# A change to a kernel

A Trainium2 kernel in raw Bass. Each change is traced through the code before it is run; then its result is given, and at the end why.

## The inputs

From the reference program:

~~~python
kernel_name = 'mk_adaln_attn_ffn_d1_seqx_r8_1b65b6'
~~~

The reference program's inputs, by name, type and shape:

~~~text
x: float32 [4, 256, 128]
cond_1024: float32 [4, 128]
L0_cond_w_q: float32 [128, 128]
L0_cond_b_q: float32 [128]
L0_cond_w_k: float32 [128, 128]
L0_cond_b_k: float32 [128]
L0_cond_w_v: float32 [128, 128]
L0_cond_b_v: float32 [128]
L0_cond_w_o: float32 [128, 128]
L0_cond_b_o: float32 [128]
L0_cond_w_f1: float32 [128, 512]
L0_cond_b_f1: float32 [512]
L0_cond_w_f2: float32 [512, 128]
L0_cond_b_f2: float32 [128]
L0_cond_w_ada: float32 [128, 768]
L0_cond_b_ada: float32 [768]
L0_attn_W_dq: float32 [128, 32]
L0_attn_W_uq: float32 [32, 128]
L0_attn_W_dkv: float32 [128, 32]
L0_attn_W_uk: float32 [32, 128]
L0_attn_W_uv: float32 [32, 128]
L0_attn_W_o: float32 [128, 128]
L0_cond2_Wx: float32 [128, 512]
L0_cond2_Wh: float32 [128, 512]
L0_cond2_b: float32 [512]
L0_ffn_w1: float32 [128, 512]
L0_ffn_b1: float32 [512]
L0_ffn_w2: float32 [512, 128]
L0_ffn_b2: float32 [128]
~~~

## The kernel

This version passes the check below. Parts that the changes do not touch are left out, as marked.

~~~python
import math
from contextlib import ExitStack
import concourse.bass as bass
from concourse import mybir
ALU = mybir.AluOpType
ACT = mybir.ActivationFunctionType
AX = mybir.AxisListType
F32 = mybir.dt.float32
F16 = mybir.dt.float16
BF16 = mybir.dt.bfloat16
I32 = mybir.dt.int32
B, S, D, H = 4, 256, 128, 16
HD = D // H
FF = 512
P = 128
HALVES = S // P
TILES = B * HALVES
GROUP = 4
NG = H // GROUP
FC = FF // P
VP = 32
SIDE = TILES // 2
LN_EXP = "natural_log_exp_and_others"
TANH_EXP = "exp_and_others"
EPS = 1e-7
MAX_TANH_ARG = 1.0 - 1e-5
CLIP = math.atanh(0.9999899864196777)
LN_EPS = 1e-6
TINY = EPS * EPS
SERIES_TO = 0.25
def _beta(a, b):
    return math.exp(math.lgamma(a) + math.lgamma(b) - math.lgamma(a + b))
HEADS_UP = _beta(HD / 2, 0.5) / _beta(D / 2, 0.5)
SCALE = 1.0 / math.sqrt(HD)
MASKED = -1e30
QK_SCALE = 1024.0
SLOTS = 4
ROOT_BITS = float(0x5F1FFFF9)
ROOT_S = 0.375
ROOT_K = 0.703952253 * ROOT_S
ROOT_C = ROOT_K * 2.38924456
LN2 = math.log(2.0)
LN_BITS = LN2 / 2 ** 23
LN_FROM = -(127.0 - 0.0450466) * LN2
(X_SQ, ARG, IS_SMALL, LN_MINUS, LN_PLUS, N_SQ, ALPHA, V_FACTOR, ROOT, NEWTON, GUARDED) = range(11)
FRONT_COLS = 11
(A_IN, A_MOD, NORM_SQ, NORM_MOD, Y, Y_MOD, T1, T1_MOD, T2, T2_MOD, FACT, Y_FACTOR, XY, U_NORM, TANH_N, Y_SQ, X_WEIGHT,
 U_WEIGHT, DENOM, XSQ, RATIO, R_SQ, SMALL, SERIES, QUOT, LOG, EXPD, MEAN_SQ) = range(28)
SIDE_COLS = 28
STEPS = 32
CHUNKS = S // STEPS
GW = 4 * B
H_SCALE = 4096.0
W_SCALE = 16.0
A_SCALE = H_SCALE * W_SCALE
BF16_PARTS = 3
BIAS_ROWS = BF16_PARTS * 4
VW = HD + 1
def adaln_attention_lstm_ffn(nc, x, cond, w_q, b_q, w_k, b_k, w_v, b_v, w_o, b_o, w_f1, b_f1, w_f2, b_f2,
                             w_ada, b_ada, W_dq, W_uq, W_dkv, W_uk, W_uv, W_o, Wx, Wh, b_g, w1, b1, w2, b2, out):
    with ExitStack() as ctx:
        def sb(name, shape, dt=F32):
            return ctx.enter_context(nc.sbuf_tensor(name, shape, dt))
        def ps(name, shape, dt=F32):
            return ctx.enter_context(nc.psum_tensor(name, shape, dt))
        def sem(name):
            return ctx.enter_context(nc.semaphore(name))
        def flat(a):
            return a.rearrange("p t n -> p (t n)")
# ... lines 70 to 96 left out
        w_mla = sb("w_mla", [P, 3, D])
# ... lines 98 to 103 left out
        wox = sb("wox", [P, 4, D])
# ... lines 105 to 144 left out
        coT = sb("coT", [P, 2, B, STEPS])
        qz = sb("qz", [P, 2, B, GROUP, STEPS])
        kT = sb("kT", [P, B, S])
        vbd = sb("vbd", [P, B, CHUNKS, H, VW])
# ... lines 149 to 153 left out
        bg_parts = p_mla[0:1].rearrange("p a n -> p (a n)").bitcast(BF16)[:, 0:BIAS_ROWS * D].rearrange("p (r n) -> p r n", n=D)
        gates = sb("gates", [P, 2, 5 * B])
        pr = sb("pr", [P, 2, 2 * B])
        h_fac = sb("h_fac", [P, 2, B, 3])
        h_off = sb("h_off", [P, 2, B, 3], F16)
        h_low = sb("h_low", [P, 2, B, 3], F16)
        h0 = sb("h0", [P, B])
# ... lines 161 to 163 left out
        xT = flat(x_tm[:])
        oT = qS[:].rearrange("p g n -> p (g n)").bitcast(F32)[:, 0:B * S]
        bank = ps("bank", [P, 8, 512])
        ld_x = sem("ld_x")
# ... lines 168 to 218 left out
        log_out = sem("log_out")
        s_sq_in = sem("s_sq_in")
        s_sq_out = sem("s_sq_out")
        v_ready = sem("v_ready")
# ... lines 223 to 248 left out
        mqk_ready = sem("mqk_ready")
        mv_mm = sem("mv_mm")
        mv_ready = sem("mv_ready")
        ms_mm = sem("ms_mm")
# ... lines 253 to 258 left out
        mo_turned = sem("mo_turned")
        moT_ready = sem("moT_ready")
        h_ready = sem("h_ready")
        hb_ready = sem("hb_ready")
        hist_ready = sem("hist_ready")
        gates_mm = sem("gates_mm")
        gates_act = sem("gates_act")
        c_new = sem("c_new")
        th_act = sem("th_act")
        p_ready = sem("p_ready")
# ... lines 269 to 275 left out
        def doubled(a):
            return a.unsqueeze(2).to_broadcast([P, TILES * H, 2, HD])
        x_tiles = x.rearrange("b (h p) d -> p (b h) d", p=P)
        x_steps = x.rearrange("b (c t) d -> b t c d", t=STEPS)
        out_steps = out.rearrange("b (c t) d -> c t b d", t=STEPS)
        def row(a):
            return a.rearrange("(a n) -> a n", a=1)
        def spread(a, n=P):
            return row(a).partition_broadcast(n).rearrange("p a n -> p (a n)")
        def column(a, c):
            return a.rearrange("(c p) -> p c", c=c)
        UNITS = [(k, g, bp, jp) for k in range(HALVES) for g in range(NG) for bp in range(2) for jp in range(2)]
        PER_GROUP = 4
        PER_HALF = NG * PER_GROUP
        EVEN, ODD = (6, 0), (7, 1)
        def unit_count(c):
            return NG if c < 4 else 2 * NG
        def unit_base(c):
            return sum(unit_count(i) for i in range(c))
        def unit_of(c, u):
            if c < 4:
                return u, (0, 1, 2, 3), 3 + u % 2, u % 2
            gp, bp, odd = u // 4, u // 2 % 2, u % 2
            return 2 * gp + odd, (2 * bp, 2 * bp + 1), (3, 0)[bp] + odd, 2 * bp + odd
        def bank_free(c, u):
            m = unit_base(c) + u
            if c < 4 or (c == 4 and u < 2):
                return m - 1
            return m - 3 if c > 4 or u >= 4 else 0
        PAIR_EVERY = (7, 7, 7, 7, 5, 6, 6, 6)
        SCORES_FROM = 8
        def pair_from(c, q):
            return SCORES_FROM + PAIR_EVERY[c] * q
        def values_at(c, i):
            for q in range(unit_count(c) // 2):
                j = i - pair_from(c, q) - 8
                if c < 4 and 0 <= j < 2:
                    return 2 * q + j, 0, c + 1
                if c >= 4 and q % 2 and 0 <= j < 4:
                    cut = (c + 2) // 2
                    return 2 * (q // 2) + j // 2, (0, cut)[j % 2], (cut, c + 1)[j % 2]
        def values_end(c):
            return pair_from(c, unit_count(c) // 2 - 1) + (9 if c < 4 else 11)
        def chunk_span(c):
            return values_end(c) + 4
        INPUTS_AT = {STEPS - 4: (0, 2), STEPS - 3: (2, 4), STEPS - 2: (4, 6), STEPS - 1: (6, 9)}
        free_steps = [t for t in range(S) if t % STEPS not in INPUTS_AT]
        free_of = {t: i for i, t in enumerate(free_steps)}
        CHUNK_FROM = {1: 0, 2: 18, 3: 40, 4: 72, 5: 94, 6: 119, 7: 144}
        def attending(t):
            i = free_of.get(t)
            if i is not None:
                for c, i0 in CHUNK_FROM.items():
                    if 0 <= i - i0 < chunk_span(c):
                        yield c, i - i0
        VEC_AT = dict(second=0, joined=0, log1=12, log2=15, moved=25, v_ready=37, squared0=39, squared1=42, squared2=46, squared3=51,
                      f1_factor=60, fed=64, third=71, fourth=76)
        ACT_AT = dict(bent=11, log1=14, log2=23, moved=31, v_turned=35, up0=37, up1=40, up2=44, up=62, third=69, fourth=75)
        PE_AT = dict(projected=30, v_turned=33, up0=35, up1=38, up2=41, up3=47, normed=51)
        FFN_FROM = free_steps[CHUNK_FROM[7] + values_end(7)] + 3
        FFN_EVERY = 6
        PIECES = [(c, 0, P) for c in range(CHUNKS - 1)] + [(CHUNKS - 1, 0, P - VP), (CHUNKS - 1, P - VP, P)]
        LAST = len(PIECES) - 1
        FFN_STEPS = [FFN_FROM + FFN_EVERY * c for c in range(CHUNKS - 1)] + [S - VP // B]
        def feeding(t):
            for p, t0 in enumerate(FFN_STEPS):
                if 0 <= t - t0 < 6:
                    yield p, t - t0
        def until(chain, mark):
            for m in chain:
                if m == mark:
                    return
            assert mark == "end", mark
        class Pace:
            def __init__(self, chain, table, mark):
                self.chain, self.table, self.at = chain, table, table[mark]
            def go(self, t, most):
                for _ in range(most):
                    if t < self.at:
                        return
                    m = next(self.chain, "end")
                    if m is not None:
                        self.at = S if m == "end" else self.table[m]
        @block.sync
        def _(sp):
# ... lines 361 to 388 left out
            sp.dma_start(wf1[:], w_f1).then_inc(ld_cff, 16)
            sp.dma_start(bf1[:], column(b_f1, FC), allow_slow_non_contiguous=True).then_inc(ld_cff, 16)
            sp.dma_start(wf2[:], w_f2.rearrange("(c p) d -> p c d", p=P)).then_inc(ld_cff, 16)
            sp.dma_start(bf2[:], spread(b_f2)).then_inc(ld_cff, 16)
            sp.dma_start(w1s[:], w1).then_inc(ld_rnn, 16)
            sp.dma_start(b1s[:], column(b1, FC), allow_slow_non_contiguous=True).then_inc(ld_rnn, 16)
            sp.dma_start(w2s[:], w2.rearrange("(c p) d -> p c d", p=P)).then_inc(ld_rnn, 16)
            sp.dma_start(b2s[:], row(b2)).then_inc(ld_rnn, 16)
# ... lines 397 to 404 left out
        def _(pool):
# ... lines 406 to 410 left out
            pool.wait_ge(zeros, 1)
            nc.gpsimd.memset(vaug[:, :, :, HD:HD + 1], HEADS_UP).then_inc(zeros, 1)
            pool.wait_ge(consts, 2)
            nc.gpsimd.tensor_copy(identh[:], ident[:]).then_inc(consts, 1)
# ... lines 415 to 430 left out
            for i in range(BF16_PARTS):
                nc.gpsimd.affine_select(out=gate_cols[:], in_=gate_cols[:], compare_op=ALU.not_equal, fill=1.0, base=-4 * i,
                                        pattern=[[0, STEPS], [-1, 4], [0, B]], channel_multiplier=1).then_inc(masks, 1)
                pool.wait_ge(masks, 13 + i)
            pool.wait_ge(w_ready, 4)
            bias = bg[:].rearrange("a g n -> a (g n)")
            for i in range(BF16_PARTS):
                part = bg_parts[:, 4 * i:4 * i + 4, :].rearrange("a g n -> a (g n)")
                nc.gpsimd.tensor_copy(part, bias).then_inc(bias_part, 1)
                pool.wait_ge(bias_part, 2 * i + 1)
                if i < BF16_PARTS - 1:
                    nc.gpsimd.tensor_tensor(bias, bias, part, ALU.subtract).then_inc(bias_part, 1)
                    pool.wait_ge(bias_part, 2 * i + 2)
            pool.wait_ge(w_ready, 7)
            nc.gpsimd.tensor_tensor(whb[:], wh[:], wha[:], ALU.subtract).then_inc(w_ready, 1)
        @block.scalar
        def _(act):
# ... lines 448 to 450 left out
            def col(k):
                return small[:, k, :]
            def root(a, y):
                taken[0] += 1
                act.wait_ge(roots_in, taken[0])
                nc.scalar.activation(y, a, ACT.Ln).then_inc(act_ch, 1)
                taken[1] += 1
                act.wait_ge(act_ch, taken[1])
                nc.scalar.activation(y, y, ACT.Exp, scale=-0.5).then_inc(roots_out, 1)
            def squared(src):
                for k in range(2):
                    taken[2] += 1
                    act.wait_ge(sq_in, taken[2])
                    ts = slice(TILES // 2 * k, TILES // 2 * (k + 1))
                    nc.scalar.activation(flat(tb[:, ts]), flat(src[:, ts]), ACT.Square).then_inc(sq_out, 1)
# ... lines 466 to 486 left out
            act.wait_ge(w_mla_mm, 1)
            nc.scalar.activation(w_mla[:, 0, :], bank[:, 4, 0:D], ACT.Copy).then_inc(w_mla_ready, 1)
            nc.scalar.activation(w_mla[:, 1:3, :].rearrange("p a n -> p (a n)"), bank[:, 5, D:3 * D], ACT.Copy).then_inc(w_mla_ready, 1)
            act.wait_ge(ld_wx, 16 * 6)
            for w in (wx, bg):
# ... lines 492 to 500 left out
            act.wait_ge(wox_mm, 1)
            nc.scalar.activation(wox[:].rearrange("p g n -> p (g n)"), bank[:, 6, :], ACT.Copy).then_inc(wox_ready, 1)
            nc.scalar.preload_act_table_set(TANH_EXP)
            for g in range(NG):
                act.wait_ge(q_turned, g + 1)
                nc.scalar.activation(qS[:, g, :], bank[:, NG + g, :].bitcast(F16), ACT.Copy).then_inc(qT_ready, 1)
            def exps(first, last):
                for w in range(first, last):
                    act.wait_ge(score_mm, w + 1)
                    if w >= 6:
                        act.wait_ge(pv_mm, w // 2 - 2)
                    nc.scalar.activation(p_cond[w % 6], bank[:, 2 * (w % 2):2 * (w % 2) + 2, :].rearrange("p k n -> p (k n)"),
                                         ACT.Exp, scale=SCALE / QK_SCALE ** 2).then_inc(exp_done, 1)
            def o_copy(g):
                act.wait_ge(pv_mm, 2 * (NG + g + 1))
                nc.scalar.activation(oTs[:, 2 + g, :].rearrange("p (s b) -> p b s", b=B),
                                     bank[:, 4, :].rearrange("p (b s) -> p b s", b=B), ACT.Copy).then_inc(o_copied, 1)
            def side(k):
                base = (EVEN[k], ODD[k])
                ta_k, tb_k, v_k = (a[:, SIDE * k:SIDE * (k + 1)] for a in (ta, tb, v_tm))
                def sums(e, src, dst):
                    for i in range(SIDE):
                        act.wait_ge(s_sq_in, 5 * k + e + 1)
                        ins = nc.scalar.activation((condR if e in (1, 4) else junk)[:, i, :], src[:, i, :], ACT.Square, accum_out=sm[:, k, dst, i:i + 1])
                        if i == SIDE - 1:
                            ins.then_inc(s_sq_out, 1)
                        if i % 2:
                            yield
                def bent(n):
                    act.wait_ge(tanh_in, 2 * k + n + 1)
                    nc.scalar.activation(sm[:, k, TANH_N, :], sm[:, k, U_NORM, :], ACT.Tanh).then_inc(tanh_out, 1)
# ... lines 532 to 609 left out
            until(second, "first")
            def m_exp(c, u, part):
                m = unit_base(c) + u
                g, bs, at, _ = unit_of(c, u)
                n = STEPS * (c + 1)
                act.wait_ge(mx_ready, m + 1)
                if m >= 2:
                    act.wait_ge(mt_ready, 2 * m - 2)
                for i in range(len(bs) // 2 * part, len(bs) // 2 * (part + 1)):
                    ins = nc.scalar.activation(p_mla[:, m % 2, i * n:(i + 1) * n], bank[:, at, i * n:(i + 1) * n],
                                               ACT.Exp, bias=mx[:, m % 2, i:i + 1])
                ins.then_inc(mp_ready, 1)
            def attend(c, i):
                if i == 1:
                    act.wait_ge(co_turned, c + 1)
                    nc.scalar.activation(coT[:, c % 2].rearrange("p b t -> p t b"), bank[:, 2, 0:P].rearrange("p (t b) -> p t b", b=B),
                                         ACT.Copy).then_inc(coT_ready, 1)
                if i in (3, 4):
                    act.wait_ge(mqk_mm, c + 1)
                    if c >= 2:
                        act.wait_ge(ms_mm, unit_base(c - 1))
                    for j in (2 * (i - 3), 2 * (i - 3) + 1):
                        nc.scalar.activation(qz[:, c % 2, :, j, :], bank[:, 2, P:2 * P].rearrange("p (b t) -> p b t", b=B), ACT.Copy,
                                             scale=head_col[:, j:j + 1])
                if i == 5:
                    nc.scalar.activation(kT[:, :, STEPS * c:STEPS * c + STEPS], bank[:, 2, 2 * P:3 * P].rearrange("p (b t) -> p b t", b=B),
                                         ACT.Copy).then_inc(mqk_ready, 1)
                for q in range(unit_count(c) // 2):
                    j = i - pair_from(c, q) - 3
                    if 0 <= j < 4:
                        m_exp(c, 2 * q + j // 2, j % 2)
                if i == values_end(c) + 3:
                    act.wait_ge(mo_turned, c + 1)
                    nc.scalar.activation(oT[:, P * c:P * c + P].rearrange("p (t b) -> p b t", b=B),
                                         bank[:, 5, 2 * P:3 * P].rearrange("p (b t) -> p b t", b=B), ACT.Copy).then_inc(moT_ready, 1)
            for i in range(chunk_span(0)):
                attend(0, i)
# ... lines 647 to 649 left out
            def gelu(p):
                c, a, z = PIECES[p]
                act.wait_ge(ff_mm, p + 1)
                if 2 <= p < LAST:
                    act.wait_ge(y_mm, p - 1)
                for f in range(FC):
                    nc.scalar.activation(gel[:, c % 2, f, a:z], bank[:, c % 2, f * P + a:f * P + z], ACT.Gelu,
                                         scale=1.0 / H_SCALE, bias=b1s[:, f:f + 1]).then_inc(gel_ready, 1)
            rest = Pace(second, ACT_AT, "bent")
            for t in range(S):
                k = t % 2
                src = bank[:, 6 + (t // STEPS) % 2, (t % STEPS) * GW:(t % STEPS + 1) * GW]
                if t == 0:
                    act.wait_ge(c_new, 1)
                act.wait_ge(gates_mm, t + 1)
                nc.scalar.activation(gates[:, k, 0:GW], src, ACT.Tanh, scale=1.0 / A_SCALE).then_inc(gates_act, 1)
                act.wait_ge(c_new, t + 2)
                nc.scalar.activation(h_fac[:, k, :, 1], gates[:, 1 - k, 4 * B:5 * B], ACT.Tanh, scale=0.5).then_inc(th_act, 1)
                for c, i in attending(t):
                    attend(c, i)
# ... lines 670 to 675 left out
        def _(vec):
            counts = {}
            def go(ins, signal=None):
                s = dve if signal is None else signal
                ins.then_inc(s, 1)
                counts[id(s)] = counts.get(id(s), 0) + 1
                return s
            def done(s=dve):
                vec.wait_ge(s, counts[id(s)])
            def step(ins, signal=None):
                done(go(ins, signal))
            V = nc.vector
            def wide(a):
                return a.unsqueeze(2).to_broadcast([P, SIDE, D])
            def col(k):
                return small[:, k, :]
# ... lines 692 to 706 left out
            def rsqrt(a, y, t, asked_since=0):
                vec.wait_ge(roots_out, counts[id(roots_in)] - asked_since)
                step(V.tensor_tensor(t, y, y, ALU.mult))
                step(V.scalar_tensor_tensor(t, t, -0.5, a, ALU.mult, ALU.mult))
                step(V.scalar_tensor_tensor(y, t, 1.5, y, ALU.add, ALU.mult))
            def half(a, k):
                n = a.shape[1] // 2
                return a[:, n * k:n * (k + 1)]
# ... lines 715 to 764 left out
            def head_sums(t):
                vec.wait_ge(squares, t + 1)
                go(V.tensor_reduce(hn[:, :, t, :], q_sq[:, :, t], AX.X, ALU.add))
# ... lines 768 to 787 left out
            for a in (0, 1):
                V.scalar_tensor_tensor(q_f[:, a * n:a * n + n, :], q_f[:, a * n:a * n + n, :], QK_SCALE,
                                       hn_g[:, a * n:a * n + n].unsqueeze(2).to_broadcast([P, n, HD]), ALU.mult, ALU.mult).then_inc(qk_scaled, 1)
            vec.wait_ge(zeros, 2)
            V.tensor_tensor(vaug[:].rearrange("p t h v -> p (t h) v")[:, :, 0:HD], q_f[:, 2 * n:3 * n, :],
                            hn_g[:, 2 * n:3 * n].unsqueeze(2).to_broadcast([P, TILES * H, HD]), ALU.mult).then_inc(vaug_ready, 1)
            vec.wait_ge(qk_scaled, 2)
            vec.wait_ge(q_high, 1)
# ... lines 796 to 812 left out
            def side(k):
# ... lines 814 to 816 left out
                def at(name):
                    return sm[:, k, name, :]
                def cell(name, i):
                    return sm[:, k, name, i:i + 1]
                def on(ins):
                    go(ins, late)
                def root(a, y, wide=1):
                    def at(name):
                        return sm[:, k, name:name + wide, :].rearrange("p a n -> p (a n)")
# ... lines 826 to 849 left out
                def clip(e):
                    vec.wait_ge(s_sq_out, 5 * k + e + 1)
                    on(V.tensor_scalar(at(A_IN), at(NORM_SQ), TINY, None, ALU.max))
                    yield
                    yield from root(A_IN, FACT)
                    done(late)
                    on(V.tensor_scalar(at(FACT), at(FACT), CLIP, 1.0, ALU.mult, ALU.min))
                    yield
                def join(e, n, sources, square, part, results):
                    done(s_sq_in)
                    for i in range(2):
# ... lines 861 to 1037 left out
                for i in range(SIDE):
                    ins = V.scalar_tensor_tensor(v_k[:, i, :], ta_k[:, i, :], cell(FACT, i), adaR[:, 1, :], ALU.mult, ALU.add)
                    on(ins) if i < SIDE - 1 else go(ins, s_sq_in)
                    if i % 2:
                        yield
# ... lines 1043 to 1045 left out
                for i in range(2):
                    ins = V.tensor_tensor(v_k[:, 2 * i:2 * i + 2], v_k[:, 2 * i:2 * i + 2], wide(at(FACT))[:, 2 * i:2 * i + 2], ALU.mult)
                    on(ins) if i == 0 else go(ins, v_ready)
                    yield
                yield "v_ready"
# ... lines 1051 to 1063 left out
                for i in range(SIDE):
                    ins = V.scalar_tensor_tensor(ta_k[:, i, :], bank[:, base[1], i * P:(i + 1) * P], cell(FACT, i), bf2[:], ALU.mult, ALU.add)
                    on(ins) if i < SIDE - 1 else go(ins, s_sq_in)
                    if i % 2:
                        yield
# ... lines 1069 to 1072 left out
            def o_copy(g):
                vec.wait_ge(pv_mm, 2 * (g + 1))
                if g >= 2:
                    vec.wait_ge(o_turned, g - 1)
                V.tensor_copy(oTs[:, g % 2, :].rearrange("p (s b) -> p b s", b=B),
                              bank[:, 4 + g % 2, :].rearrange("p (b s) -> p b s", b=B)).then_inc(o_copied, 1)
# ... lines 1079 to 1094 left out
            go(V.memset(h_fac[:], 0.0))
            go(V.memset(h_off[:], 0.0))
            until(second, "first")
            def m_max(c, u):
                m = unit_base(c) + u
                g, bs, at, _ = unit_of(c, u)
                n = STEPS * (c + 1)
                vec.wait_ge(ms_mm, m + 1)
                if m >= 2:
                    vec.wait_ge(mp_ready, 2 * m - 2)
                V.tensor_reduce(mx[:, m % 2, 0:len(bs)], bank[:, at, 0:len(bs) * n].rearrange("p (b n) -> p b n", n=n), AX.X, ALU.max,
                                negate=True).then_inc(mx_ready, 1)
            def m_turn(c, u, part):
                m = unit_base(c) + u
                g, bs, _, to = unit_of(c, u)
                n = STEPS * (c + 1) * len(bs) // 2
                vec.wait_ge(mp_ready, 2 * m + part + 1)
                if NG * c + g >= 2:
                    vec.wait_ge(mpv_mm, NG * c + g - 1)
                V.transpose(pt_mla[:, to, n * part:n * (part + 1)], p_mla[:, m % 2, n * part:n * (part + 1)]).then_inc(mt_ready, 1)
            def attend(c, i):
                if i in (8, 9):
                    bs = slice(2 * (i - 8), 2 * (i - 8) + 2)
                    vec.wait_ge(mv_mm, c + 1)
                    V.tensor_tensor(vbd[:, bs, c, :, 0:HD], bank[:, 2, 256 * (i - 8):256 * (i - 8) + 256].rearrange("p (b h d) -> p b h d", b=2, d=HD),
                                    head_full[:].rearrange("p (h d) -> p h d", d=HD).unsqueeze(1).to_broadcast([P, 2, H, HD]),
                                    ALU.mult).then_inc(mv_ready, 1)
                for q in range(unit_count(c) // 2):
                    j = i - pair_from(c, q) - 2
                    if 0 <= j < 2:
                        m_max(c, 2 * q + j)
                    if 2 <= j < 6:
                        m_turn(c, 2 * q + (j - 2) // 2, j % 2)
                if i == values_end(c) + 1:
                    vec.wait_ge(mpv_mm, NG * (c + 1))
                    if c:
                        vec.wait_ge(mo_turned, c)
                    tr = bank[:, 5, 0:H * VW].rearrange("p (h v) -> p h v", v=VW)
                    go(V.reciprocal(rdm[:], tr[:, :, HD]), mr_ready)
                    done(mr_ready)
                    V.tensor_tensor(mo[:], tr[:, :, 0:HD], rdm[:].unsqueeze(2).to_broadcast([P, H, HD]), ALU.mult).then_inc(mo_normed, 1)
            for i in range(chunk_span(0)):
                attend(0, i)
            until(second, "second")
            step(V.memset(gates[:], 0.0), c_new)
            done()
            step(V.memset(h_off[:, :, :, 0], -1.0))
            def result(p):
                c, a, z = PIECES[p]
                vec.wait_ge(y_mm, p + 1)
                if 2 <= p < LAST:
                    vec.wait_ge(stored[c % 2], 16 * (c // 2))
                V.tensor_tensor(o_sb[a:z, c % 2, :], bank[a:z, 2 + c % 2, 0:D], x_tb[a:z, c, :], ALU.add).then_inc(y_ready, 1)
            rest = Pace(second, VEC_AT, "second")
            for t in range(S):
                k = t % 2
                vec.wait_ge(gates_act, t + 1)
                V.scalar_tensor_tensor(pr[:, k, :], gates[:, k, B:3 * B], 1.0, gates[:, k, 3 * B:5 * B], ALU.add, ALU.mult).then_inc(p_ready, 1)
                V.tensor_scalar(h_fac[:, k, :, 2], gates[:, k, 0:B], 1.0, 0.5 * H_SCALE, ALU.add, ALU.mult)
                vec.wait_ge(p_ready, t + 1)
                V.scalar_tensor_tensor(gates[:, 1 - k, 4 * B:5 * B], pr[:, k, B:2 * B], 0.5, pr[:, k, 0:B], ALU.mult, ALU.add).then_inc(c_new, 1)
                rest.go(t, 1)
                vec.wait_ge(th_act, t + 1)
                V.tensor_tensor(h_off[:, k, :, 2], h_fac[:, k, :, 2], h_fac[:, k, :, 1], ALU.mult).then_inc(h_ready, 1)
                vec.wait_ge(h_ready, t + 1)
                V.tensor_tensor_scan(h_low[:, k].rearrange("p b s -> p (b s)"), h_fac[:, k].rearrange("p b s -> p (b s)"),
                                     h_off[:, k].rearrange("p b s -> p (b s)"), 0.0, ALU.mult, ALU.subtract).then_inc(hb_ready, 1)
                V.tensor_tensor(hist[:, t, :], h_fac[:, k, :, 2], h_fac[:, k, :, 1], ALU.mult).then_inc(hist_ready, 1)
                jobs = 0
                for c, i in attending(t):
                    attend(c, i)
                    jobs += 1
                rest.go(t, 3 if jobs == 0 else 2)
                for p, i in feeding(t):
                    if i == 5:
# ... lines 1170 to 1172 left out
        def _(pe):
            T = nc.tensor
# ... lines 1175 to 1178 left out
            for bb in range(B):
                ins = T.matmul(bank[:, 1 + bb // 2, bb % 2 * 2 * D:(bb % 2 + 1) * 2 * D], condR[:, bb], ada_w[:, 0:2 * D], start=True, stop=True)
                if bb % 2:
                    ins.then_inc(ada_mm, 1)
            T.matmul(bank[:, 3, :], condS[:].rearrange("p t b -> p (t b)"), ada_w[:, 2 * D:6 * D], start=True, stop=True).then_inc(ada_mm, 1)
            for k in range(2):
                pe.wait_ge(sq_in, k + 1)
# ... lines 1186 to 1190 left out
            for t in range(TILES):
                pe.wait_ge(vT_ready, 1 + t // 4)
                if t >= 4:
                    pe.wait_ge(qkv_ready, t - 3)
                T.matmul(bank[:, 2 + t % 4, 0:3 * D], vT[:, t, :], wqkv[:].rearrange("p a n -> p (a n)"), start=True, stop=True).then_inc(qkv_mm, 1)
            pe.wait_ge(ld_mla, 16 * 6)
            pe.wait_ge(qkv_ready, 8)
# ... lines 1198 to 1200 left out
            for i, (rows, w) in enumerate(((slice(0, 32), wu[0:32, 0, :]), (slice(32, 64), wu[32:64, 0, :]), (slice(32, 64), wu[32:64, 1, :]))):
                ins = T.matmul(bank[:, 4 + min(i, 1), i * D:(i + 1) * D], wdT[rows, :], w, start=True, stop=True)
            ins.then_inc(w_mla_mm, 1)
            pe.wait_ge(ld_xtb, 64)
# ... lines 1205 to 1209 left out
            pe.wait_ge(woT_ready, 1)
            T.matmul(bank[:, 6, :], woT[:], wx[:].rearrange("p g n -> p (g n)"), start=True, stop=True).then_inc(wox_mm, 1)
            pe.wait_ge(consts, 4)
            for pair, low, base, signal in ((q_pair, q_low, NG, q_turned), (k_pair, k_low, 0, k_turned)):
                pe.wait_ge(low, 1)
                if base:
                    pe.wait_ge(w_mla_ready, 2)
                    pe.wait_ge(wox_ready, 1)
                else:
                    pe.wait_ge(xT_ready, 2)
                stacks = pair[:].rearrange("p (t g j) s d -> p t g (j s d)", t=TILES, g=NG)
                for g in range(NG):
                    for t in range(TILES):
                        ins = T.transpose(bank[:, base + g, :].bitcast(F16)[:, t * P:(t + 1) * P], stacks[:, t, g], identh[:])
                    ins.then_inc(signal, 1)
            def scores(w):
                k, g, bp, jp = UNITS[w]
                if w >= 2:
                    pe.wait_ge(exp_done, w - 1)
                for i in range(4):
                    bb, kc = 2 * bp + i // 2, i % 2
                    for j in (2 * jp, 2 * jp + 1):
                        rows = slice(SLOTS * HD * j, SLOTS * HD * (j + 1))
                        ins = T.matmul(bank[:, 2 * (w % 2) + j % 2, i * P:(i + 1) * P], kS[rows, g, bb * S + kc * P:bb * S + (kc + 1) * P],
                                       qS[rows, g, bb * S + k * P:bb * S + (k + 1) * P], start=True, stop=True,
                                       tile_position=(SLOTS * HD * j, 0), skip_group_check=True)
                ins.then_inc(score_mm, 1)
            def values(q):
                k, g, bp, _ = UNITS[2 * q]
                pe.wait_ge(exp_done, 2 * q + 2)
                if bp == 0:
                    if k == 0 and g >= 2:
                        pe.wait_ge(o_copied, g - 1)
                    if k:
                        pe.wait_ge(o_copied, NG + g)
                to = 4 + g % 2 if k == 0 else 4
                for i in range(4):
                    bb, kc = 2 * bp + i // 2, i % 2
                    for j in range(GROUP):
                        ins = T.matmul(bank[VP * j:VP * j + VP, to, bb * P:(bb + 1) * P], vaug[:, HALVES * bb + kc, GROUP * g + j, :],
                                       p_cond[(2 * q + j // 2) % 6][:, 512 * (j % 2) + i * P:512 * (j % 2) + (i + 1) * P],
                                       start=(kc == 0), stop=(kc == 1), tile_position=(0, VP * j), skip_group_check=True)
                ins.then_inc(pv_mm, 1)
            def pairs(first, last):
                for q in range(first, last):
                    for w in (2 * q + 2, 2 * q + 3):
                        if w < len(UNITS):
                            scores(w)
                    values(q)
            def side(k):
                base = (EVEN[k], ODD[k])
                for g in range(NG):
# ... lines 1262 to 1266 left out
                    for c in range(SIDE):
                        ins = T.transpose(bank[:, base[g % 2], c * P:(c + 1) * P], oTs[:, (2 + g if k else g % 2), c * P:(c + 1) * P], ident[:])
                    ins.then_inc(o_turned, 1)
                    yield f"turn{g}"
# ... lines 1271 to 1278 left out
                for c in range(SIDE):
                    ins = T.matmul(bank[:, base[1], c * P:(c + 1) * P], vT[:, c, :], wo_c[:], start=True, stop=True)
                ins.then_inc(attn_mm, 1)
                yield "projected"
# ... lines 1283 to 1288 left out
                for f in range(FC):
                    if f >= 2:
                        pe.wait_ge(f1_ready, FC * k + f - 1)
                    for i in range(2):
                        ins = T.matmul(bank[:, base[1 - f % 2], 256 * i:256 * i + 256], wf1[:, f * P:(f + 1) * P],
                                       flat(vT[:, SIDE + 2 * i:SIDE + 2 * i + 2]), start=True, stop=True, skip_group_check=True)
                        if i:
                            ins.then_inc(f1_mm, 1)
# ... lines 1297 to 1299 left out
                for f in range(FC):
                    pe.wait_ge(f1_sq, FC * k + f + 1)
                    for c in range(SIDE):
                        ins = T.matmul(bank[:, base[0], c:c + 1], f1q[:, f, c * P:(c + 1) * P], ones[:, 0:1],
                                       start=(f == 0 and c == 0), stop=True, skip_group_check=True)
                    yield
                ins.then_inc(f1_norm, 1)
                yield "normed"
                for c in range(SIDE):
                    for f in range(FC):
                        ins = T.matmul(bank[:, base[1], c * P:(c + 1) * P], f1T[:, f, c * P:(c + 1) * P], wf2[:, f, :], start=(f == 0), stop=(f == FC - 1))
                        if f % 2 == 1 and f < FC - 1:
                            yield
                    if c == SIDE - 1:
                        ins.then_inc(f2_mm, 1)
                    yield
                yield "end"
            def m_scores(c, q, part):
                n = STEPS * (c + 1)
                pair = [unit_of(c, 2 * q + odd) for odd in range(2)]
                if part == 0:
                    if q == 0:
                        pe.wait_ge(mqk_ready, c + 1)
                    free = bank_free(c, 2 * q + 1)
                    if free > 0:
                        pe.wait_ge(mp_ready, 2 * free)
                bs = pair[0][1]
                for i in range(len(bs) // 2 * part, len(bs) // 2 * (part + 1)):
                    for g, _, at, _ in pair:
                        rows = slice(32 * g, 32 * g + 32)
                        T.matmul(bank[:, at, i * n:(i + 1) * n], qz[rows, c % 2, bs[i]].rearrange("p j t -> p (j t)"), kT[rows, bs[i], 0:n],
                                 start=(i == 0), stop=True, skip_group_check=True, tile_position=(32 * g, 0))
                if part:
                    for g, _, at, _ in pair:
                        rows = slice(32 * g, 32 * g + 32)
                        T.matmul(bank[:, at, 0:len(bs) * n].rearrange("p (b n) -> p b n", n=n)[:, :, n - STEPS:n], sel32[rows, :],
                                 mask32[rows, :].unsqueeze(1).to_broadcast([32, len(bs), STEPS]),
                                 start=False, stop=True, skip_group_check=True, tile_position=(32 * g, 0)).then_inc(ms_mm, 1)
            def m_values(c, g, first_kb, end_kb):
                n = STEPS * (c + 1)
                us = [u for u in range(unit_count(c)) if unit_of(c, u)[0] == g]
                if first_kb == 0:
                    pe.wait_ge(mt_ready, 2 * (unit_base(c) + us[-1]) + 2)
                    if g == 0:
                        pe.wait_ge(mv_ready, 2 * c + 2)
                        if c:
                            pe.wait_ge(moT_ready, c)
                for kb in range(first_kb, end_kb):
                    for u in us:
                        _, bs, _, place = unit_of(c, u)
                        for i, b in enumerate(bs):
                            ins = T.matmul(bank[32 * b:32 * b + 32, 5, g * GROUP * VW:(g + 1) * GROUP * VW],
                                           pt_mla[:, place, i * n + kb * STEPS:i * n + (kb + 1) * STEPS],
                                           vbd[:, b, kb, GROUP * g:GROUP * (g + 1), :].rearrange("p j v -> p (j v)"),
                                           start=(kb == 0), stop=(kb == c), skip_group_check=True, tile_position=(0, 32 * b))
                if end_kb == c + 1:
                    ins.then_inc(mpv_mm, 1)
            def attend(c, i):
                if i == 0:
                    pe.wait_ge(co_out, c + 1)
                    if c:
                        pe.wait_ge(mv_ready, 2 * c)
                    T.transpose(bank[:, 2, 0:P], co_tm[:, c, :], ident[:]).then_inc(co_turned, 1)
                if i == 2:
                    pe.wait_ge(coT_ready, c + 1)
                    for j in range(2):
                        ins = T.matmul(bank[:, 2, (1 + j) * P:(2 + j) * P], w_mla[:, j, :], coT[:, c % 2].rearrange("p b t -> p (b t)"),
                                       start=True, stop=True, skip_group_check=True)
                    ins.then_inc(mqk_mm, 1)
                if i in (6, 7):
                    if i == 6:
                        pe.wait_ge(mqk_ready, c + 1)
                    for b in range(2 * (i - 6), 2 * (i - 6) + 2):
                        for j in range(GROUP):
                            ins = T.matmul(bank[32 * j:32 * j + 32, 2, b * P:(b + 1) * P], coT[:, c % 2, b, :], w_mla[:, 2, :],
                                           start=True, stop=True, skip_group_check=True, tile_position=(0, 32 * j))
                    if i == 7:
                        ins.then_inc(mv_mm, 1)
                for q in range(unit_count(c) // 2):
                    j = i - pair_from(c, q)
                    if 0 <= j < 2:
                        m_scores(c, q, j)
                taken = values_at(c, i)
                if taken:
                    m_values(c, *taken)
                if i == values_end(c) + 2:
                    pe.wait_ge(mo_normed, c + 1)
                    T.transpose(bank[:, 5, 2 * P:3 * P], mo[:].rearrange("p h d -> p (h d)"), ident[:]).then_inc(mo_turned, 1)
            def inputs_of(c, parts):
                acc = bank[:, 6 + c % 2, :]
                by_gate = acc.rearrange("p (t g b) -> p t g b", g=4, b=B)
                cols = slice(c * P, (c + 1) * P)
                for i in parts:
                    if i == 0:
                        T.matmul(acc, bg_rows[:], gate_cols[:], start=True, stop=True, skip_group_check=True)
                    elif i <= 4:
                        T.matmul(by_gate[:, :, i - 1, :], wx[:, i - 1, :], xT[:, cols], start=False, stop=True, skip_group_check=True)
                    else:
                        if i == 5:
                            pe.wait_ge(moT_ready, c + 1)
                        ins = T.matmul(by_gate[:, :, i - 5, :], wox[:, i - 5, :], oT[:, cols], start=False, stop=True, skip_group_check=True)
                if parts[-1] == 8:
                    return ins
            pe.wait_ge(kT_ready, NG)
            pe.wait_ge(qT_ready, NG)
            pe.wait_ge(vaug_ready, 1)
            first, second = side(0), side(1)
            scores(0)
            scores(1)
            for g in range(NG):
                pairs(2 * g, 2 * g + 1)
                if g:
                    until(first, f"turn{g - 1}")
                pairs(2 * g + 1, 2 * g + 2)
            until(first, f"turn{NG - 1}")
            until(first, "turned")
            pairs(8, 9)
            until(first, "projected")
            pairs(9, 15)
            until(first, "v_turned")
            until(first, "up1")
            pairs(15, 16)
            until(second, "turn0")
            until(first, "up3")
            until(second, "turn1")
            until(first, "normed")
            until(first, "end")
            until(second, "turn3")
            until(second, "turned")
            until(second, "projected")
            pe.wait_ge(s_sq_in, 4)
            pe.wait_ge(bias_ready, 16)
            pe.wait_ge(masks, 15)
            inputs_of(0, range(0, 5))
            pe.wait_ge(vbd_ones, 1)
            pe.wait_ge(w_ready, 9)
            for g in range(4):
                T.matmul(bank[:, 6, g * B:(g + 1) * B], wh[:, g, :], h0[:], start=False, stop=True, skip_group_check=True)
            for i in (*range(6), 8, 9, 6, 7, *range(10, chunk_span(0))):
                attend(0, i)
            inputs_of(0, range(5, 9)).then_inc(gates_mm, 1)
            def ffn_up(p, fs=range(FC)):
                c, a, z = PIECES[p]
                if fs[0] == 0:
                    pe.wait_ge(hist_ready, STEPS * c + z // B)
                    if p >= 2:
                        pe.wait_ge(gel_ready, FC * (p if p == LAST else p - 1))
                for f in fs:
                    ins = T.matmul(bank[:, c % 2, f * P + a:f * P + z], w1s[:, f * P:(f + 1) * P],
                                   hist[:, c * STEPS + a // B:c * STEPS + z // B, :].rearrange("p t b -> p (t b)"), start=True, stop=True)
                if fs[-1] == FC - 1:
                    ins.then_inc(ff_mm, 1)
            def ffn_down(p, parts):
                c, a, z = PIECES[p]
                y = bank[a:z, 2 + c % 2, 0:D]
                at = dict(tile_position=(0, a)) if z - a <= VP else {}
                for i in parts:
                    if i == 0:
                        if 2 <= p < LAST:
                            pe.wait_ge(y_ready, p - 1)
                        T.matmul(y, ones[0:1, a:z], b2s[:], start=True, stop=False, **at)
                        T.matmul(y, oT[:, c * P + a:c * P + z], wo_m[:], start=False, stop=False, **at)
                    else:
                        pe.wait_ge(gel_ready, FC * p + i)
                        ins = T.matmul(y, gel[:, c % 2, i - 1, a:z], w2s[:, i - 1, :], start=False, stop=(i == FC), **at)
                if parts[-1] == FC:
                    ins.then_inc(y_mm, 1)
            rest = Pace(second, PE_AT, "projected")
            for t in range(S):
                k = (t + 1) % 2
                acc = bank[:, 6 + (t // STEPS) % 2, (t % STEPS) * GW:(t % STEPS + 1) * GW]
                if t:
                    pe.wait_ge(h_ready, t)
                def add(w, h):
                    for g in range(4):
                        ins = T.matmul(acc[:, g * B:(g + 1) * B], w[:, g, :], h, start=False, stop=True, skip_group_check=True)
                    return ins
                if t:
                    add(wha, h_off[:, k, :, 2])
                    add(whb, h_off[:, k, :, 2])
                    pe.wait_ge(hb_ready, t)
                    add(wha, h_low[:, k, :, 2]).then_inc(gates_mm, 1)
                for c, i in attending(t):
                    attend(c, i)
                rest.go(t, 1)
                if t % STEPS in INPUTS_AT and t < S - STEPS:
                    inputs_of(t // STEPS + 1, range(*INPUTS_AT[t % STEPS]))
                for p, i in feeding(t):
                    if i in (0, 1):
                        ffn_up(p, range(2 * i, 2 * i + 2))
                    if i in (2, 3, 4):
                        ffn_down(p, (range(0, 1), range(1, 3), range(3, 5))[i - 2])
            ffn_down(LAST, range(0, 1))
            ffn_up(LAST)
            ffn_down(LAST, range(1, FC + 1))
_INS = ['x', 'cond_1024', 'L0_cond_w_q', 'L0_cond_b_q', 'L0_cond_w_k', 'L0_cond_b_k', 'L0_cond_w_v', 'L0_cond_b_v',
        'L0_cond_w_o', 'L0_cond_b_o', 'L0_cond_w_f1', 'L0_cond_b_f1', 'L0_cond_w_f2', 'L0_cond_b_f2', 'L0_cond_w_ada',
        'L0_cond_b_ada', 'L0_attn_W_dq', 'L0_attn_W_uq', 'L0_attn_W_dkv', 'L0_attn_W_uk', 'L0_attn_W_uv', 'L0_attn_W_o',
        'L0_cond2_Wx', 'L0_cond2_Wh', 'L0_cond2_b', 'L0_ffn_w1', 'L0_ffn_b1', 'L0_ffn_w2', 'L0_ffn_b2']
def kernel(**inputs):
    import numpy as np
    import concourse.bacc as bacc
    from concourse.bass_utils import run_bass_kernel_spmd
    nc = bacc.Bacc("TRN2", target_bir_lowering=False, num_devices=1)
    arrays, args = {}, []
    for name in _INS:
        a = np.ascontiguousarray(inputs[name])
        arrays[f"in_{name}"] = a
        args.append(nc.dram_tensor(f"in_{name}", a.shape, mybir.dt.from_np(a.dtype), kind="ExternalInput").ap())
    args.append(nc.dram_tensor("out_y", (B, S, D), F32, kind="ExternalOutput").ap())
# ... lines 1510 to 1513 left out
~~~

## The check

Each version is built for the chip and then run in the instruction-level simulator with its race detector on. The run must end, and the outputs must be finite and agree with the reference within bounds. A version can fail by a data race, a semaphore race, a deadlock, NaN or inf, wrong values, a read of memory that it has not written, or a refusal by the build. The simulator fills memory that was never written with NaN and refuses most reads of bytes that still belong to an earlier tile.

## Change 1, to the kernel above

~~~diff
--- before.py
+++ after.py
@@ -293,12 +293,16 @@
         def unit_base(c):
             return sum(unit_count(i) for i in range(c))
         def unit_of(c, u):
+            if c == 0:
+                return u, (0, 1, 2, 3), (3, 4, 0, 1)[u], u
             if c < 4:
                 return u, (0, 1, 2, 3), 3 + u % 2, u % 2
             gp, bp, odd = u // 4, u // 2 % 2, u % 2
             return 2 * gp + odd, (2 * bp, 2 * bp + 1), (3, 0)[bp] + odd, 2 * bp + odd
         def bank_free(c, u):
             m = unit_base(c) + u
+            if c == 0:
+                return 0
             if c < 4 or (c == 4 and u < 2):
                 return m - 1
             return m - 3 if c > 4 or u >= 4 else 0
@@ -318,6 +322,7 @@
             return pair_from(c, unit_count(c) // 2 - 1) + (9 if c < 4 else 11)
         def chunk_span(c):
             return values_end(c) + 4
+        SOON = 8
         INPUTS_AT = {STEPS - 4: (0, 2), STEPS - 3: (2, 4), STEPS - 2: (4, 6), STEPS - 1: (6, 9)}
         free_steps = [t for t in range(S) if t % STEPS not in INPUTS_AT]
         free_of = {t: i for i, t in enumerate(free_steps)}
@@ -1115,8 +1120,8 @@
             def attend(c, i):
                 if i in (8, 9):
                     bs = slice(2 * (i - 8), 2 * (i - 8) + 2)
-                    vec.wait_ge(mv_mm, c + 1)
-                    V.tensor_tensor(vbd[:, bs, c, :, 0:HD], bank[:, 2, 256 * (i - 8):256 * (i - 8) + 256].rearrange("p (b h d) -> p b h d", b=2, d=HD),
+                    vec.wait_ge(mv_mm, c + 2 if c else i - 7)
+                    V.tensor_tensor(vbd[:, bs, c, :, 0:HD], bank[:, 2 if c else 7, 256 * (i - 8):256 * (i - 8) + 256].rearrange("p (b h d) -> p b h d", b=2, d=HD),
                                     head_full[:].rearrange("p (h d) -> p h d", d=HD).unsqueeze(1).to_broadcast([P, 2, H, HD]),
                                     ALU.mult).then_inc(mv_ready, 1)
                 for q in range(unit_count(c) // 2):
@@ -1133,12 +1138,19 @@
                     go(V.reciprocal(rdm[:], tr[:, :, HD]), mr_ready)
                     done(mr_ready)
                     V.tensor_tensor(mo[:], tr[:, :, 0:HD], rdm[:].unsqueeze(2).to_broadcast([P, H, HD]), ALU.mult).then_inc(mo_normed, 1)
-            for i in range(chunk_span(0)):
-                attend(0, i)
+            step(V.memset(gates[:], 0.0), c_new)
+            step(V.memset(h_off[:, :, :, 0], -1.0))
+            attend(0, 8)
+            for q in range(2):
+                for u in (2 * q, 2 * q + 1):
+                    m_max(0, u)
+                if q:
+                    attend(0, 9)
+                for u in (2 * q, 2 * q + 1):
+                    for part in range(2):
+                        m_turn(0, u, part)
+            attend(0, values_end(0) + 1)
             until(second, "second")
-            step(V.memset(gates[:], 0.0), c_new)
-            done()
-            step(V.memset(h_off[:, :, :, 0], -1.0))
             def result(p):
                 c, a, z = PIECES[p]
                 vec.wait_ge(y_mm, p + 1)
@@ -1320,6 +1332,8 @@
                 if part == 0:
                     if q == 0:
                         pe.wait_ge(mqk_ready, c + 1)
+                    if c == 0 and q == 1:
+                        pe.wait_ge(s_sq_in, 6)
                     free = bank_free(c, 2 * q + 1)
                     if free > 0:
                         pe.wait_ge(mp_ready, 2 * free)
@@ -1367,13 +1381,13 @@
                                        start=True, stop=True, skip_group_check=True)
                     ins.then_inc(mqk_mm, 1)
                 if i in (6, 7):
-                    if i == 6:
+                    if i == 6 and c:
                         pe.wait_ge(mqk_ready, c + 1)
                     for b in range(2 * (i - 6), 2 * (i - 6) + 2):
                         for j in range(GROUP):
-                            ins = T.matmul(bank[32 * j:32 * j + 32, 2, b * P:(b + 1) * P], coT[:, c % 2, b, :], w_mla[:, 2, :],
+                            ins = T.matmul(bank[32 * j:32 * j + 32, 2 if c else 7, b * P:(b + 1) * P], coT[:, c % 2, b, :], w_mla[:, 2, :],
                                            start=True, stop=True, skip_group_check=True, tile_position=(0, 32 * j))
-                    if i == 7:
+                    if i == 7 or c == 0:
                         ins.then_inc(mv_mm, 1)
                 for q in range(unit_count(c) // 2):
                     j = i - pair_from(c, q)
@@ -1400,6 +1414,11 @@
                         ins = T.matmul(by_gate[:, :, i - 5, :], wox[:, i - 5, :], oT[:, cols], start=False, stop=True, skip_group_check=True)
                 if parts[-1] == 8:
                     return ins
+            def first_inputs(c, gs, t0, t1):
+                acc = bank[:, 6 + c % 2, :].rearrange("p (t g b) -> p t g b", g=4, b=B)
+                for g in gs:
+                    ins = T.matmul(acc[:, t0:t1, g, :], wox[:, g, :], oT[:, c * P + t0 * B:c * P + t1 * B], start=False, stop=True, skip_group_check=True)
+                return ins
             pe.wait_ge(kT_ready, NG)
             pe.wait_ge(qT_ready, NG)
             pe.wait_ge(vaug_ready, 1)
@@ -1413,8 +1432,10 @@
                 pairs(2 * g + 1, 2 * g + 2)
             until(first, f"turn{NG - 1}")
             until(first, "turned")
-            pairs(8, 9)
+            scores(18)
+            scores(19)
             until(first, "projected")
+            values(8)
             pairs(9, 15)
             until(first, "v_turned")
             until(first, "up1")
@@ -1435,9 +1456,18 @@
             pe.wait_ge(w_ready, 9)
             for g in range(4):
                 T.matmul(bank[:, 6, g * B:(g + 1) * B], wh[:, g, :], h0[:], start=False, stop=True, skip_group_check=True)
-            for i in (*range(6), 8, 9, 6, 7, *range(10, chunk_span(0))):
-                attend(0, i)
-            inputs_of(0, range(5, 9)).then_inc(gates_mm, 1)
+            attend(0, 0)
+            attend(0, 2)
+            attend(0, 6)
+            for q in range(2):
+                m_scores(0, q, 0)
+                m_scores(0, q, 1)
+            attend(0, 7)
+            for g in range(NG):
+                m_values(0, g, 0, 1)
+            attend(0, values_end(0) + 2)
+            pe.wait_ge(moT_ready, 1)
+            first_inputs(0, range(4), 0, SOON).then_inc(gates_mm, 1)
             def ffn_up(p, fs=range(FC)):
                 c, a, z = PIECES[p]
                 if fs[0] == 0:
@@ -1482,6 +1512,9 @@
                 for c, i in attending(t):
                     attend(c, i)
                 rest.go(t, 1)
+                if t < 4:
+                    pe.wait_ge(gates_act, t + 1)
+                    first_inputs(0, (t,), SOON, STEPS)
                 if t % STEPS in INPUTS_AT and t < S - STEPS:
                     inputs_of(t // STEPS + 1, range(*INPUTS_AT[t % STEPS]))
                 for p, i in feeding(t):
~~~

### Trace

1. The hunks in order.
 - `unit_of` and `bank_free`: chunk 0 units take banks 3, 4, 0, 1 and `pt_mla` places 0..3, and `bank_free` returns 0.
 - `SOON = 8`.
 - Vector `attend`, i = 8, 9: chunk 0 reads bank 7, waiting `mv_mm` 1 then 2. Later chunks wait c+2.
 - Vector main line: `gates` and `h_off` memsets move up, `done()` goes, and chunk 0 is written out.
 - `m_scores`: adds `s_sq_in` >= 6 for c = 0, q = 1.
 - PE `attend`, i = 6, 7: bank 7 for c = 0, no `mqk_ready` wait, an `mv_mm` increment at each.
 - `first_inputs`: new, bank 6.
 - `pairs(8, 9)` is split around `projected`.
 - PE chunk 0 is written out, and four `first_inputs` calls enter the loop, t = 0..3.

2. Units. For c = 0, n = 32 and four batches give 128 columns, which fits a bank. Places 2 and 3 already exist, since chunks 4 and up use `2 * bp + odd`. Does chunk 1 still find its banks free? For u = 1, m = 5, `bank_free` gives 4 and the wait is `mp_ready` >= 8, which covers both halves of all four chunk 0 units.

3. Banks 0 and 1 under unit pair q = 1. Side 1 has `base = (0, 1)` and its projection writes bank 1. Sums e = 0 of side 1 waits `s_sq_in` >= 5*1+0+1 = 6. Could that increment lie behind Vector's chunk 0 work, giving a cycle? `side` and `join` are partly left out, so its place is not printed in full. The Scalar queue also runs `until(second, "first")` before its chunk 0 work, which fits 6 being reached beforehand. No cycle follows from the printed lines.

4. Deadlock in the written-out order.
 - PE: transpose, `mqk`, values for b = 0, 1 (`mv_mm` 1), scores q = 0 and q = 1 (`ms_mm` 4), values for b = 2, 3 (`mv_mm` 2), then `m_values` 0..3.
 - Vector: i = 8, maxima 0 and 1, turns 0 and 1 (`mt_ready` 4), maxima 2 and 3 (`mp_ready` 2 and 4), i = 9 (`mv_ready` 2), turns 2 and 3.
 - Turn of u = 2 waits `mpv_mm` >= 1. PE's `m_values(0, 0)` needs `mt_ready` 2 and `mv_ready` 2, both already issued ahead of that turn.
 - Turn of u = 3 needs `mpv_mm` 2, which needs `mt_ready` 4.
 - Scalar's exponentials m = 2 and 3 need `mt_ready` 2 and 4.
 Everything advances.

5. Do the direct `attend` calls trigger stray work? `pair_from(0, q)` is 8 and 15, and `values_end(0)` = 24. At i = 8 and 9, Vector's j is -2, -1 or lower. At 25 it is 15 and 8. PE at 26 gives 18 and 11, and `values_at(0, 26)` has j = 10 and 3, neither below 2. No extra unit is issued.

6. Removed `done()`. `go(V.memset(h_off[:], 0.0))` is followed by `step(V.memset(h_off[:, :, :, 0], -1.0))`. Is the write-after-write ordered? Between them stands `step(V.memset(gates[:], 0.0), c_new)`, which waits for `c_new` 1 from an instruction queued after the first memset. The Trainium skill gives VectorE a strict FIFO queue, and the drain keeps the next operation from starting until the pipe is empty. The last `step` waits on the whole `dve` count, so the scan sees every memset. This closes.

7. Split of `pairs(8, 9)`. Scores 18 and 19 wait `exp_done` 17 and 18. Exponentials 18 and 19 need `pv_mm` >= 7, which `values(6)` gives. Nothing before `projected` is seen to need it.

8. `first_inputs`. Steps 0..7 are added before `gates_mm` 1. At t = 0..3 PE waits `gates_act` t+1, so Scalar has finished its read of bank 6, and the next read needs `gates_mm` t+2, which PE raises after. Step 8 is read after t = 3, when all four gates are in. Values and bank order hold.

9. Bank 7 at entry. Side 0's last Vector read of bank 7, the f2 line, carries `go(ins, s_sq_in)`. The indices used by `sums` suggest this is count 4, which PE waits on before `inputs_of(0, range(0, 5))`. `inputs_of(1)` reuses bank 7 at t = 28, after `mv_ready` 2 was waited in `m_values`. Both ends look ordered.

10. Bank 7 between its halves. PE i = 6 writes columns 0..255 and raises `mv_mm` to 1. Vector i = 8 passes `vec.wait_ge(mv_mm, ... i - 7)` at 1 and reads `bank[:, 7, 0:256]`. PE i = 7 then writes columns 256..511 of the same bank, all four quadrants through `32 * j`. Does any wait put that write after the read? PE's waits between i = 6 and i = 7 are:
 - `mqk_ready` >= 1, raised by Scalar after its `kT` copy. Scalar reached it through `co_turned` and `mqk_mm`, neither of which depends on Vector's i = 8.
 - `s_sq_in` >= 6, raised by Vector's side 1 work, which stands before i = 8 on that queue.
 - `bank_free` is 0, so no `mp_ready` wait.
 - `if i == 6 and c` drops the other wait, and i = 7 has none.
 `mv_ready` is first waited in `m_values(0, 0)`, after the write.

11. Does it count that the columns differ? The Trainium skill's PSUM page says a TensorE write and a VectorE read in one bank and quadrant collide even at disjoint columns, and asks for guarding by bank and quadrant. The old order raised `mv_mm` only after both halves, so Vector never read bank 2 while PE filled it. At the tail, `ffn_down(LAST)` writes partitions 96..127 of bank 3 while `result` may read 0..95, which are different quadrants.

12. Could timing hide it? Scalar must make four `qz` copies and one `kT` copy, and PE two score pairs, before i = 7, so Vector's read may well be over by then. That is likelihood, not order: nothing stops Vector's i = 8 from being late.

13. Weighing. Deadlock, wrong values and unwritten reads close on the printed lines, with the side 1 count inferred. The one open fault is the unordered pair on bank 7, Vector's read of columns 0..255 against PE's write of 256..511. A detector that goes by ordering would report it as a bank conflict; one that goes by simulated overlap could let it through. The forecast is a data race.

Verdict before the run: it fails with a data race (chance of passing: 36 in 100).

### Result

The version failed with a data race.

~~~text
PsumBankConflict: PSUM bank conflict (core 0): PE WRITE(bank) and the earlier DVE READ(bank) both use PSUM bank 7, partitions 0-31, and nothing orders them: the earlier instruction is DVE instruction #338 and engine PE is only synchronized with DVE instructions through #323.
Prior Instruction I-2585 : DVE TensorTensor wait:S[mv_mm]>=1 out=[dt.float32@vbd_set:[[4608, 128], [1152, 2], [9, 16], [1, 8]]] in=[dt.float32@bank_set+3584:[[4096, 128], [1, 256]], dt.float32@head_full_set:[[128, 128], [0, 2], [1, 128]]] op=AluOpType.mult  update:S[mv_ready]++1
Current Instruction I-6822 :  PE Matmult out=[dt.float32@bank_set+3840:[[4096, 32], [1, 128]]] in=[dt.float32@w_mla_set+256:[[384, 128], [1, 128]], dt.float32@coT_set+64:[[256, 128], [1, 32]]] start_tensor_calc=True stop_tensor_calc=True tile_size=(128, 32) tile_position=(0, 0) 
~~~

## Trying a fix

Step 10 found it: DVE I-2585 (#338) reads `bank_set+3584`, bank 7 columns 0..255, after mv_mm>=1. PE I-6822 writes `+3840`, column 256, for b = 2, j = 0, yet PE is ordered only through #323. PE's i = 7 must wait for `mv_ready` 1, which that read raises.

~~~diff
--- before.py
+++ after.py
@@ -1384,4 +1384,6 @@
                     if i == 6 and c:
                         pe.wait_ge(mqk_ready, c + 1)
+                    if i == 7 and c == 0:
+                        pe.wait_ge(mv_ready, 1)
                     for b in range(2 * (i - 6), 2 * (i - 6) + 2):
                         for j in range(GROUP):
~~~

The wait puts all i = 7 writes after Vector's i = 8 read. No cycle arises: that read needs only `mv_mm` 1, raised at i = 6. The second `mv_ready` increment follows `mv_mm` 2, hence the new wait, so its count is safe. Later chunks keep both halves behind one increment. The remaining risk lies in what the stopped run never reached: `m_values`, the early `first_inputs`, and the left-out side 1 lines around banks 0 and 1. Chance of passing: 86 in 100.

The patched version passed the check.

The pass confirms the cause and settles, in the simulator, the forecast's doubts about later lines; no chip run was made. The patch cures the fault and keeps the split signal, giving up the overlap of PE's second half with Vector's first read. "must wait" is too strong: a different, free bank for one half would also do. "needs only `mv_mm` 1" omits Vector's earlier queue work, partly in left-out lines. No other printed place needs this mend.

## Why change 1 failed

The rule is the PSUM page of the Trainium skill: two engines that access one bank and quadrant at the same time collide even at disjoint columns. The original kernel raised `mv_mm` only after both halves, so Vector read a finished bank. On a chip an overlap would raise `PSUM_COLLISION` and could corrupt the read (not run).

The trace in hindsight. The forecast was right. Step 10 decided it, with the missing wait between the halves; step 11 supplied the bank rule.

Step 6 is false in its reason: "the drain keeps the next operation from starting until the pipe is empty". The VectorE page adds that a next op that is not held starts earlier, and that the drain is no data-visibility fence. The strict queue and the `c_new` wait carry that point instead; the patched version keeps these lines.

Step 9's "count 4" and step 3's place of `s_sq_in` 6 rest on left-out lines. The result settles step 13's doubt whether the detector goes by order or by overlap: "nothing orders them". The patched version settles the deadlock doubt of step 3, in the simulator.

To carry over. When one completion signal for a PSUM bank is split so that a reader starts on the first half, check that the second half's matmul either waits for that read or writes another bank or other quadrants; disjoint columns in the same bank and quadrant are not enough.
